# A change to a kernel

A Trainium2 kernel in raw Bass. Each change is traced through the code before it is run; then its result is given, and at the end why.

## The inputs

From the reference program:

~~~python
kernel_name = 'mk_dlrm_tower_d1_rec_r8_d11b2b'
~~~

The reference program's inputs, by name, type and shape:

~~~text
dense_ctx: float32 [512, 16]
ids: int32 [512, 32]
tbl_0: float32 [1000, 16]
tbl_1: float32 [1000, 16]
tbl_2: float32 [1250, 16]
tbl_3: float32 [125000, 16]
tbl_4: float32 [1000, 16]
tbl_5: float32 [125000, 16]
tbl_6: float32 [1250, 16]
tbl_7: float32 [125000, 16]
tbl_8: float32 [1000, 16]
tbl_9: float32 [125000, 16]
tbl_10: float32 [125000, 16]
tbl_11: float32 [125000, 16]
tbl_12: float32 [125000, 16]
tbl_13: float32 [12500, 16]
tbl_14: float32 [125000, 16]
tbl_15: float32 [1000, 16]
tbl_16: float32 [12500, 16]
tbl_17: float32 [1000, 16]
tbl_18: float32 [1000, 16]
tbl_19: float32 [1250, 16]
tbl_20: float32 [1000, 16]
tbl_21: float32 [1000, 16]
tbl_22: float32 [1250, 16]
tbl_23: float32 [1000, 16]
tbl_24: float32 [1250, 16]
tbl_25: float32 [1000, 16]
tbl_26: float32 [1250, 16]
tbl_27: float32 [12500, 16]
tbl_28: float32 [1000, 16]
tbl_29: float32 [12500, 16]
tbl_30: float32 [12500, 16]
tbl_31: float32 [12500, 16]
W_top1: float32 [208, 512]
b_top1: float32 [512]
W_top2: float32 [512, 256]
b_top2: float32 [256]
W_top3: float32 [256, 1]
L0_rec_W0: float32 [32, 32, 64]
L0_rec_W1: float32 [32, 64, 64]
L0_rec_W2: float32 [32, 64, 64]
~~~

## The kernel

This version passes the check below.

~~~python
from contextlib import ExitStack
import concourse.bass as bass
from concourse import mybir
F32 = mybir.dt.float32
I32 = mybir.dt.int32
ALU = mybir.AluOpType
ACT = mybir.ActivationFunctionType
AX = mybir.AxisListType
BATCH, FIELDS, DIM = 512, 32, 16
HID = 64
P = 128
TILES = BATCH // P
TCOLS = DIM * P
CH = 512
PC = 2 * CH
KT = FIELDS * HID // P
GR = 4
UNIT = 2
UPJ = KT // UNIT
L0U = 2
DENSE = 16
HOT = ((18, 20, 22, 24), (19, 21, 23, 25), (0, 2), (17, 26), (1,))
HP, HOT_C = 125, 10
HOT_TABLES = [t for group in HOT for t in group]
COLD = [t for t in range(FIELDS) if t not in HOT_TABLES]
def hot_place(t):
    return 2 * DIM * (t % 8 // 2), t // 8, t % 2
assert all(len({hot_place(t)[0] for t in group}) == len(group) for group in HOT)
TOP1, TOP2 = 512, 256
M1, M2 = TOP1 // P, TOP2 // P
X0ROWS = FIELDS + DIM
MADE = 2
TRANSPOSE_AT = 6
ZR = 4
PZR = 2
JOBS = ("L1a", "L0b", "L2a", "L1b", "L0c", "L2b")
POOL_UNITS = {"L1a": 2, "L2a": 2, "L1b": 2, "L2b": 2}
POOL_UNITS_LAST = {"L1a": 3, "L2a": 2, "L1b": 2, "L2b": 2}
POOL_AT = {0: (), 1: (5,), 2: (4, 7), 3: (3, 5, 7)}
FIRST = 16
BETWEEN = 3
GATHERS = {"L1a": range(FIRST, FIELDS), "L2a": range(0), "L1b": range(0, 10), "L2b": range(10, FIRST)}
GRANULES = {1: (0, 1, 2, 3), 2: (2, 3, 0, 1)}
def layer(job):
    return int(job[1])
class Counts:
    def __init__(self, last):
        self.last = last
        self.jobs = [j for j in JOBS if not (last and j == "L0c")]
        self.share = POOL_UNITS_LAST if last else POOL_UNITS
        self.dve, self.pool, self.mm, at, pat, mat = {}, {}, {}, 0, 0, 0
        self.dve_ends, self.pool_ends = [], []
        for j in self.jobs:
            self.dve[j], self.pool[j] = at, pat
            self.mm[j] = mat
            if layer(j) == 0:
                self.dve_ends += [mat + n + 1 for n in range(L0U)]
                mat += L0U + 1
            else:
                for pos in range(UPJ):
                    (self.pool_ends if pos in POOL_AT[self.share[j]] else self.dve_ends).append(mat + pos + 1)
                mat += UPJ
            at += L0U if layer(j) == 0 else UPJ - self.share[j]
            pat += self.share.get(j, 0)
        self.dve_units, self.pool_units, self.mm_units = at, pat, mat
    def pool_at(self, job):
        return POOL_AT[self.share[job]]
    def units(self, job):
        n = {True: 0, False: 0}
        for pos in range(UPJ):
            on_pool = pos in self.pool_at(job)
            yield pos, GRANULES[layer(job)][pos // 2], pos % 2, on_pool, n[on_pool]
            n[on_pool] += 1
    def job_number(self, job, i):
        return 6 * i + 2 + self.jobs.index(job)
    def dve_before(self, job, i):
        return L0U + i * BODY.dve_units + self.dve[job]
    def pool_before(self, job, i):
        return i * BODY.pool_units + self.pool[job]
    def used(self, job, i, granule):
        return self.mm_before(job, i) + 2 * GRANULES[layer(job)].index(granule) + 2
    def job_end(self, job, i):
        n = L0U if layer(job) == 0 else UPJ - self.share[job]
        return self.dve_before(job, i) + n, self.pool_before(job, i) + self.share.get(job, 0)
    def mm_before(self, job, i):
        return L0U + 1 + i * BODY.mm_units + self.mm[job]
    def mm_end(self, job, i):
        return self.mm_before(job, i) + (L0U + 1 if layer(job) == 0 else UPJ)
    def mm_when_free(self, job, n, on_pool, i):
        mine, before, ring = (self.pool_ends, BODY.pool_ends, PZR) if on_pool else (self.dve_ends, BODY.dve_ends, ZR)
        u = (self.pool if on_pool else self.dve)[job] + n - ring
        off = mine[u] if u >= 0 else max(before[u] - BODY.mm_units, -L0U)
        return L0U + 1 + i * BODY.mm_units + off
BODY, LAST = Counts(False), Counts(True)
assert BODY.dve_units % ZR == 0 and BODY.pool_units % PZR == 0
assert sorted(t for ts in GATHERS.values() for t in ts) == list(range(FIELDS))
def pair_of(job, i):
    return 2 * i + "abc".index(job[2])
def program(nc, dense_ctx, ids, tables, w_top1, b_top1, w_top2, b_top2, w_top3, w0, w1, w2, out):
    ctx = ExitStack()
    with ctx:
        def sb(name, shape, dt=F32):
            return ctx.enter_context(nc.sbuf_tensor(name, shape, dt))
        def sem(name):
            return ctx.enter_context(nc.semaphore(name))
        x0_dram = nc.dram_tensor("x0_dram", (TILES, X0ROWS, TCOLS), F32)
        w0_h2 = nc.dram_tensor("w0_h2", (FIELDS, 2 * FIELDS, HID), F32)
        w0_m2 = nc.dram_tensor("w0_m2", (X0ROWS, FIELDS, HID), F32)
        idx0 = sb("idx0", [P, FIELDS], I32)
        idx = sb("idx", [P, FIELDS], I32)
        emb = sb("emb", [P, FIELDS * DIM])
        dctx = sb("dctx", [P, DENSE])
        ident = sb("ident", [P, P])
        x0t = sb("x0t", [P, 4, P])
        rep = sb("rep", [P, PC])
        shf = sb("shf", [P, 4, PC])
        bc = sb("bc", [P, 6, GR, PC])
        z = sb("z", [P, ZR, UNIT, PC])
        pz = sb("pz", [P, PZR, UNIT, PC])
        z16 = sb("z16", [P, PC])
        xdup = sb("xdup", [P, 2, PC])
        xs = sb("xs", [P, 2, CH])
        zp = sb("zp", [P, 3, 2, P])
        zin = sb("zin", [P, 3, P])
        dense_t = sb("dense_t", [DENSE, P])
        h1 = sb("h1", [P, M1, P])
        h2 = sb("h2", [P, M2, P])
        yrow = sb("yrow", [1, P])
        w0s = sb("w0s", [P, 4, HID])
        w16s = sb("w16s", [P, HID])
        w0a = pz[:, 1, 0, 0:4 * HID].rearrange("p (t k) -> p t k", k=HID)
        w0b = pz[:, 1, 0, 4 * HID:8 * HID].rearrange("p (t k) -> p t k", k=HID)
        w16a = pz[0:DIM, 1, 0, 8 * HID:9 * HID]
        w16b = pz[0:DIM, 1, 0, 9 * HID:10 * HID]
        bc_flat = bc.rearrange("p s t c -> p (s t c)")
        used = 0
        def borrow(words):
            nonlocal used
            used += words
            assert used <= 6 * GR * PC
            return bc_flat[0:HP, used - words:used]
        ids_bc = borrow(P * FIELDS).bitcast(I32).rearrange("p (b t) -> p b t", t=FIELDS)
        row_no = borrow(2 * HOT_C).bitcast(I32).rearrange("p (k c) -> p k c", k=2)
        hot_c = {t: tables[t].shape[0] // HP for t in HOT_TABLES}
        assert all(tables[t].shape[0] == HP * c and c <= HOT_C for t, c in hot_c.items())
        hot_sizes = sorted(set(hot_c.values()))
        assert len(hot_sizes) <= 2
        hot_rows = {t: borrow(c * DIM).rearrange("p (c d) -> p c d", d=DIM) for t, c in hot_c.items()}
        odd_words = sum(c for t, c in hot_c.items() if t % 2) * 2 * DIM
        hot_odd = borrow(odd_words).rearrange("p (c d) -> p c d", d=2 * DIM)
        odd_at = {}
        for t in HOT_TABLES:
            if t % 2:
                odd_at[t] = sum(hot_c[u] for u in odd_at)
        onehot = {t: borrow(c * P).rearrange("p (c b) -> p c b", b=P) for t, c in hot_c.items()}
        used += GR * P
        assert used <= 6 * GR * PC
        pick = bc_flat[:, used - GR * P:used]
        wl = sb("wl", [P, 2, KT, HID])
        wt1 = sb("wt1", [P, 3, TOP1])
        wt1d = sb("wt1d", [DENSE, TOP1])
        wt2 = sb("wt2", [P, M1, TOP2])
        wt3 = sb("wt3", [P, M2])
        bt1 = sb("bt1", [P, M1])
        bt2 = sb("bt2", [P, M2])
        y_ps = ctx.enter_context(nc.psum_tensor("y_ps", [P, 2, CH], F32))
        x_ps = ctx.enter_context(nc.psum_tensor("x_ps", [P, 2, PC], F32))
        t_ps = ctx.enter_context(nc.psum_tensor("t_ps", [P, 4, P], F32))
        m_ps = ctx.enter_context(nc.psum_tensor("m_ps", [P, 4, P], F32))
        hot_ps = [m_ps[:, :, :], y_ps[:, 1, :].rearrange("p (q b) -> p q b", b=P)]
        ids_loaded = sem("ids_loaded")
        ids0_loaded = sem("ids0_loaded")
        ids1_loaded = sem("ids1_loaded")
        dctx_loaded = sem("dctx_loaded")
        ids_spread = sem("ids_spread")
        hot_loaded = [sem(f"hot_loaded{n}") for n in range(len(HOT))]
        hot_zeroed = sem("hot_zeroed")
        numbered = sem("numbered")
        onehot_made = sem("onehot_made")
        hot_mm = sem("hot_mm")
        hot_shifted = sem("hot_shifted")
        hot_summed = sem("hot_summed")
        gathered = sem("gathered")
        x0_transposed = sem("x0_transposed")
        x0t_ready = sem("x0t_ready")
        x0_stored = sem("x0_stored")
        l0_loaded = [sem(f"l0_loaded{n}") for n in range(L0U)]
        l0_first = [sem(f"l0_first{t}") for t in range(4)]
        rep_loaded = sem("rep_loaded")
        pick_ready = sem("pick_ready")
        repeated = sem("repeated")
        first_made = sem("first_made")
        bc_loaded = [sem(f"bc_loaded{n}") for n in range(6)]
        z_made = sem("z_made")
        z16_made = sem("z16_made")
        pz_made = sem("pz_made")
        x_ready = sem("x_ready")
        xdup_ready = sem("xdup_ready")
        xs_ready = sem("xs_ready")
        dsum_done = sem("dsum_done")
        zin_ready = sem("zin_ready")
        h1_mm = sem("h1_mm")
        h1_ready = sem("h1_ready")
        h2_mm = sem("h2_mm")
        h2_ready = sem("h2_ready")
        y_mm = sem("y_mm")
        contracted = sem("contracted")
        y_copied = sem("y_copied")
        y_stored = sem("y_stored")
        dense_transposed = sem("dense_transposed")
        dense_ready = sem("dense_ready")
        zeroed = sem("zeroed")
        ident_ready = sem("ident_ready")
        w0_copied = sem("w0_copied")
        w0_loaded = sem("w0_loaded")
        w0_summed = sem("w0_summed")
        w_loaded = sem("w_loaded")
        wt_loaded = sem("wt_loaded")
        def bc_slot(pair_parity, granule):
            return granule + (4 * pair_parity if granule < 2 else 0)
        def bc_count(job, i, granule):
            second = "abc".index(job[2])
            return 32 * (i + 1) if granule < 2 else 32 * (2 * i + second + 1)
        def parity(job):
            return "abc".index(job[2]) % 2
        made_inc = 32 // (2 * GR)
        zero_list = [zp[:], zin[:], z16[:], w16s[:]]
        block = ctx.enter_context(nc.Block())
        @block.sync
        def _(sp):
            def load_l0(base, loaded=[l0_loaded[t // UNIT] for t in range(4)], rep_loaded=l0_loaded[0]):
                sp.dma_start(rep[:, :], bass.AP(x0_dram, base, [[0, 4], [TCOLS, FIELDS], [1, PC]])).then_inc(rep_loaded, 16)
                for t in range(4):
                    if t == UNIT:
                        sp.dma_start(z16[0:DIM, :], bass.AP(x0_dram, base + DIM * TCOLS, [[TCOLS, DIM], [1, PC]])).then_inc(loaded[t], 16)
                    sp.dma_start(shf[:, t, :], bass.AP(x0_dram, base + 4 * t * TCOLS,
                                                       [[TCOLS, 4], [TCOLS, FIELDS], [1, PC]])).then_inc(loaded[t], 16)
            def load_bc(base, half, granule):
                slot = bc_slot(half, granule)
                for j in range(2):
                    sp.dma_start(bc[HID * j:HID * (j + 1), slot, :, :],
                                 bass.AP(x0_dram, base + j * TCOLS if j else base, [[0, HID], [2 * TCOLS, GR], [1, PC]])).then_inc(bc_loaded[slot], 16)
            def start(tile, half, granule=0):
                return tile * (X0ROWS * TCOLS) + (half * PC + 2 * GR * granule * TCOLS)
            sp.dma_start(idx0[:, :], ids[0:P, :]).then_inc(ids0_loaded, 16)
            sp.dma_start(ids_bc, bass.AP(ids.tensor, 0, [[0, HP], [FIELDS, P], [1, FIELDS]])).then_inc(ids_spread, 16)
            for n, group in enumerate(HOT):
                for t in group:
                    sp.dma_start(hot_rows[t], tables[t].rearrange("(p c) d -> p c d", p=HP)).then_inc(hot_loaded[n], 16)
            sp.dma_start(idx[:, :], ids[P:2 * P, :]).then_inc(ids1_loaded, 16)
            sp.dma_start(w0_h2[:, 0:FIELDS, :], w0).then_inc(w0_copied, 16)
            sp.dma_start(w0_h2[:, FIELDS:2 * FIELDS, :], w0).then_inc(w0_copied, 16)
            sp.dma_start(w0_m2[0:FIELDS, :, :], w0).then_inc(w0_copied, 16)
            sp.dma_start(w0_m2[FIELDS:X0ROWS, :, :], w0[0:DIM, :, :]).then_inc(w0_copied, 16)
            for n, w in enumerate((w1, w2)):
                for j in range(2):
                    sp.dma_start(wl[HID * j:HID * (j + 1), n, :, :],
                                 w.rearrange("(t j) h k -> j h t k", j=2)[j]).then_inc(w_loaded, 16)
            sp.wait_ge(w0_copied, 4 * 16)
            for j in range(4):
                rows = slice(FIELDS * j, FIELDS * (j + 1))
                sp.dma_start(w0a[rows, :, :], bass.AP(w0_h2, j * HID, [[(2 * FIELDS + 1) * HID, FIELDS], [4 * HID, 4], [1, HID]])).then_inc(w0_loaded, 16)
                sp.dma_start(w0b[rows, :, :], bass.AP(w0_m2, j * FIELDS * HID, [[(FIELDS + 1) * HID, FIELDS], [4 * FIELDS * HID, 4], [1, HID]])).then_inc(w0_loaded, 16)
            sp.dma_start(w16a, bass.AP(w0_h2, DIM * HID, [[(2 * FIELDS + 1) * HID, DIM], [1, HID]])).then_inc(w0_loaded, 16)
            sp.dma_start(w16b, bass.AP(w0_m2, DIM * FIELDS * HID, [[(FIELDS + 1) * HID, DIM], [1, HID]])).then_inc(w0_loaded, 16)
            for c in range(2):
                sp.dma_start(wt1[HID * c:HID * (c + 1), :, :], w_top1[0:3 * HID, :].rearrange("(l k) n -> k l n", l=3)).then_inc(wt_loaded, 16)
            sp.dma_start(wt1d[:, :], w_top1[3 * HID:3 * HID + DENSE, :]).then_inc(wt_loaded, 16)
            sp.dma_start(wt2[:, :, :], w_top2.rearrange("(t p) n -> p t n", p=P)).then_inc(wt_loaded, 16)
            with nc.allow_non_contiguous_dma(reason="a few hundred words, once"):
                sp.dma_start(wt3[:, :], w_top3.rearrange("(t p) o -> p (t o)", p=P)).then_inc(wt_loaded, 16)
                sp.dma_start(bt1[:, :], b_top1.rearrange("(t p) -> p t", p=P)).then_inc(wt_loaded, 16)
                sp.dma_start(bt2[:, :], b_top2.rearrange("(t p) -> p t", p=P)).then_inc(wt_loaded, 16)
            sp.wait_ge(x0_stored, 2 * 16)
            sp.wait_ge(zeroed, 1 + len(zero_list))
            load_l0(start(0, 0), l0_first, rep_loaded)
            for g in range(4):
                if g != MADE:
                    load_bc(start(0, 0, g), 0, g)
            sp.wait_ge(repeated, 2 * GR)
            def body(i, c):
                sp.wait_ge(contracted, c.mm_before("L1a", i))
                sp.dma_start(dctx[:, :], dense_ctx[bass.ds(i * P, P), :]).then_inc(dctx_loaded, 16)
                load_l0(start(i, 1))
                load_bc(start(i, 1, 0), 1, 0)
                load_bc(start(i, 1, 1), 1, 1)
                if not c.last:
                    sp.wait_ge(gathered, 16 * (len(COLD) + FIELDS * (i + 1)))
                    sp.dma_start(idx[:, :], ids[bass.ds((i + 2) % TILES * P, P), :]).then_inc(ids_loaded, 16)
                for g in (2, 3):
                    sp.wait_ge(contracted, c.used("L2a", i, g))
                    load_bc(start(i, 1, g), 1, g)
                if c.last:
                    return
                sp.wait_ge(x0_stored, 2 * 16 * (i + 2))
                load_l0(start(i + 1, 0))
                sp.wait_ge(contracted, c.mm_end("L2a", i))
                load_bc(start(i + 1, 0, 0), 0, 0)
                load_bc(start(i + 1, 0, 1), 0, 1)
                for g in (2, 3):
                    sp.wait_ge(contracted, c.used("L2b", i, g))
                    load_bc(start(i + 1, 0, g), 0, g)
            with sp.Fori(0, TILES - 1) as i:
                body(i, BODY)
            body(TILES - 1, LAST)
            sp.wait_ge(y_stored, 16 * (TILES + 1))
        @block.gpsimd
        def _(pool):
            pool.memset(ident[:, :], 0.0).then_inc(zeroed, 1)
            for t in zero_list:
                pool.memset(t, 0.0).then_inc(zeroed, 1)
            pool.memset(xs[:, 1, :], 0.0).then_inc(xs_ready, 1)
            pool.memset(dense_t[:, :], 0.0).then_inc(dense_ready, 1)
            pool.wait_ge(zeroed, 1)
            pool.affine_select(out=ident[:, :], in_=ident[:, :], compare_op=ALU.not_equal, fill=1.0,
                               base=0, pattern=[[-1, P]], channel_multiplier=1).then_inc(ident_ready, 1)
            for k, c in enumerate(hot_sizes):
                pool.iota(row_no[:, k, 0:c], pattern=[[1, c]], base=0, channel_multiplier=c).then_inc(numbered, 1)
            def gather(ts, idx=idx):
                for t in ts:
                    pool.indirect_dma_start(out=emb[:, DIM * t:DIM * (t + 1)], out_offset=None, in_=tables[t],
                                            in_offset=bass.IndirectOffsetOnAxis(ap=idx[:, t:t + 1], axis=0)).then_inc(gathered, 16)
            pool.wait_ge(hot_zeroed, 1)
            pool.wait_ge(ids0_loaded, 16)
            gather(COLD, idx0)
            pool.wait_ge(ids1_loaded, 16)
            pool.wait_ge(x0_transposed, 1)
            gather(range(FIRST))
            def body(i, c):
                for job in ("L1a", "L2a", "L1b", "L2b"):
                    src = layer(job) - 1
                    if c.share[job]:
                        pool.wait_ge(xdup_ready, 2 * pair_of(job, i) + src + 1)
                    for _, g, half, on_pool, n in c.units(job):
                        if not on_pool:
                            continue
                        slot = (c.pool[job] + n) % PZR
                        bslot = bc_slot(parity(job), g)
                        if n == 1 and not c.last:
                            if job == "L1b":
                                pool.wait_ge(ids_loaded, 16 * (i + 1))
                                pool.wait_ge(x0_transposed, i + 2)
                        pool.wait_ge(bc_loaded[bslot], bc_count(job, i, g))
                        pool.wait_ge(contracted, c.mm_when_free(job, n, True, i))
                        pool.tensor_tensor(out=pz[:, slot, :, :],
                                           in0=xdup[:, src, None, :].broadcast_to([P, UNIT, PC]),
                                           in1=bc[:, bslot, UNIT * half:UNIT * (half + 1), :], op=ALU.mult).then_inc(pz_made, 1)
                        if n == 0 and job == "L1a" and not c.last:
                            gather(GATHERS[job][:BETWEEN])
                    if c.last:
                        continue
                    if job[2] == "a":
                        gather(GATHERS[job][BETWEEN if job == "L1a" else 0:])
                    else:
                        with pool.If(i < TILES - 2):
                            gather(GATHERS[job])
            with pool.Fori(0, TILES - 1) as i:
                body(i, BODY)
            body(TILES - 1, LAST)
        @block.vector
        def _(dve):
            def l0_units(p, slot0, free):
                for n in range(L0U):
                    dve.wait_ge(l0_loaded[n], 3 * 16 * p)
                    dve.wait_ge(contracted, free[n])
                    dve.tensor_tensor(out=z[:, (slot0 + n) % ZR, :, :], in0=rep[:, None, :].broadcast_to([P, UNIT, PC]),
                                      in1=shf[:, UNIT * n:UNIT * (n + 1), :], op=ALU.mult).then_inc(z_made, 1)
                dve.tensor_tensor(out=z16[0:DIM, :], in0=rep[0:DIM, :], in1=z16[0:DIM, :], op=ALU.mult).then_inc(z16_made, 1)
            def dsum(number, par, lay, pr):
                dve.wait_ge(xs_ready, number + 1)
                dve.tensor_reduce(out=zp[:, lay, pr, :], in_=xs[:, par, :].rearrange("p (d b) -> p b d", b=P),
                                  op=ALU.add, axis=AX.X).then_inc(dsum_done, 1)
            def zadd(lay, number, mlps):
                dve.wait_ge(dsum_done, number + 1)
                if mlps is not None:
                    dve.wait_ge(h1_mm, mlps)
                dve.tensor_tensor(out=zin[:, lay, :], in0=zp[:, lay, 0, :], in1=zp[:, lay, 1, :], op=ALU.add).then_inc(zin_ready, 1)
            for area in (emb[:, :], hot_odd, hot_ps[0], hot_ps[1]):
                dve.memset(area, 0.0).then_inc(hot_zeroed, 1)
            dve.wait_ge(numbered, len(hot_sizes))
            dve.wait_ge(ids_spread, 16)
            for t in HOT_TABLES:
                k, c = hot_sizes.index(hot_c[t]), hot_c[t]
                dve.tensor_tensor(out=onehot[t], in0=ids_bc[:, None, :, t].broadcast_to([HP, c, P]),
                                  in1=row_no[:, k, 0:c, None].broadcast_to([HP, c, P]), op=ALU.is_equal).then_inc(onehot_made, 1)
            dve.wait_ge(zeroed, 1 + len(zero_list))
            dve.wait_ge(w0_loaded, 10 * 16)
            dve.tensor_copy(w0s[0:FIELDS, 0, :], w0a[0:FIELDS, 0, :]).then_inc(w0_summed, 1)
            dve.tensor_tensor(out=w0s[0:FIELDS, 1:4, :], in0=w0a[0:FIELDS, 1:4, :], in1=w0b[0:FIELDS, 1:4, :], op=ALU.add).then_inc(w0_summed, 1)
            for j in range(1, 4):
                rows = slice(FIELDS * j, FIELDS * (j + 1))
                dve.tensor_tensor(out=w0s[rows, :, :], in0=w0a[rows, :, :], in1=w0b[rows, :, :], op=ALU.add).then_inc(w0_summed, 1)
            dve.tensor_tensor(out=w16s[0:DIM, :], in0=w16a, in1=w16b, op=ALU.add).then_inc(w0_summed, 1)
            dve.wait_ge(ident_ready, 1)
            dve.memset(pick, 0.0).then_inc(pick_ready, 1)
            dve.wait_ge(pick_ready, 1)
            dve.tensor_copy(pick[0:FIELDS, :].rearrange("m (r n) -> m r n", n=HID),
                            ident[0:FIELDS, 2 * GR * MADE:2 * GR * (MADE + 1), None].broadcast_to([FIELDS, 2 * GR, HID])).then_inc(pick_ready, 1)
            dve.wait_ge(hot_mm, len(HOT))
            dve.tensor_copy(x0t[:, :, :], hot_ps[0]).then_inc(hot_summed, 1)
            dve.wait_ge(hot_summed, 1)
            dve.tensor_tensor(out=x0t[:, :, :], in0=x0t[:, :, :], in1=hot_ps[1], op=ALU.add).then_inc(hot_summed, 1)
            dve.wait_ge(hot_summed, 2)
            dve.wait_ge(x0_transposed, 1)
            dve.tensor_tensor(out=x0t[:, :, :], in0=x0t[:, :, :], in1=t_ps[:, :, :], op=ALU.add).then_inc(x0t_ready, 1)
            dve.wait_ge(rep_loaded, 16)
            for t in range(4):
                dve.wait_ge(l0_first[t], 16 * (2 if t == UNIT else 1))
                if t == UNIT:
                    dve.tensor_tensor(out=z16[0:DIM, :], in0=rep[0:DIM, :], in1=z16[0:DIM, :], op=ALU.mult).then_inc(z16_made, 1)
                dve.tensor_tensor(out=z[:, t // UNIT, t % UNIT, :], in0=rep[:, :], in1=shf[:, t, :],
                                  op=ALU.mult).then_inc(z_made if t % UNIT else first_made, 1)
            dsum(1, 0, 0, 0)
            def body(i, c):
                def units(job, hooks):
                    if layer(job) == 0:
                        l0_units(pair_of(job, i), L0U + c.dve[job], [c.mm_when_free(job, n, False, i) for n in range(L0U)])
                        return
                    src = layer(job) - 1
                    dve.wait_ge(x_ready, 2 * pair_of(job, i) + src + 1)
                    for _, g, half, on_pool, n in c.units(job):
                        if on_pool:
                            continue
                        if n in hooks:
                            hooks[n]()
                        bslot = bc_slot(parity(job), g)
                        dve.wait_ge(bc_loaded[bslot], bc_count(job, i, g))
                        dve.wait_ge(contracted, c.mm_when_free(job, n, False, i))
                        dve.tensor_tensor(out=z[:, (L0U + c.dve[job] + n) % ZR, :, :],
                                          in0=x_ps[:, src, None, :].broadcast_to([P, UNIT, PC]),
                                          in1=bc[:, bslot, UNIT * half:UNIT * (half + 1), :], op=ALU.mult).then_inc(z_made, 1)
                def sums(job, lay, pr, mlps=None):
                    def run():
                        number = c.job_number(job, i)
                        dsum(number, c.jobs.index(job) % 2, lay, pr)
                        if mlps is not None:
                            zadd(lay, number, mlps)
                    return run
                def sums_before():
                    dsum(6 * i + 1, 1, 2, 1)
                    zadd(2, 6 * i + 1, None)
                units("L1a", {3: sums_before})
                units("L0b", {})
                units("L2a", {2: sums("L1a", 1, 0), 5: sums("L0b", 0, 1, i + 1)})
                units("L1b", {3: sums("L2a", 2, 0)})
                if not c.last:
                    units("L0c", {})
                    units("L2b", {2: sums("L1b", 1, 1, i + 1), 5: sums("L0c", 0, 0)})
                else:
                    units("L2b", {3: sums("L1b", 1, 1, i + 1)})
                    sums("L2b", 2, 1, i + 1)()
            with dve.Fori(0, TILES - 1) as i:
                body(i, BODY)
            body(TILES - 1, LAST)
        @block.scalar
        def _(act):
            def spread(bank, src):
                for dst, done in ((x_ps, x_ready), (xdup, xdup_ready)):
                    for c in range(2):
                        for half in range(2):
                            op = act.activation(dst[HID * half:HID * (half + 1), src, CH * c:CH * (c + 1)],
                                                y_ps[HID * c:HID * (c + 1), bank, :], ACT.Relu)
                    op.then_inc(done, 1)
            def keep(bank, par):
                act.activation(xs[:, par, :], y_ps[:, bank, :], ACT.Relu).then_inc(xs_ready, 1)
            def copy_x0(tile):
                act.wait_ge(x0_transposed, tile + 1)
                act.activation(x0t[:, :, :], t_ps[:, :, :], ACT.Copy).then_inc(x0t_ready, 1)
            def store_x0(tile):
                act.wait_ge(x0t_ready, tile + 1)
                for row, quarters in ((0, 4), (FIELDS, 2)):
                    dst = bass.AP(x0_dram, tile * (X0ROWS * TCOLS) + row * TCOLS, [[P, P], [8 * TCOLS, quarters], [1, P]])
                    act.dma_start(dst, x0t[:, 0:quarters, :]).then_inc(x0_stored, 16)
            def evac(i, c, job):
                number = c.job_number(job, i)
                par = c.jobs.index(job) % 2
                act.wait_ge(contracted, c.mm_end(job, i))
                if layer(job) < 2:
                    spread(par, layer(job))
                act.wait_ge(dsum_done, number - 1)
                keep(par, par)
            def top1(n):
                act.wait_ge(h1_mm, n + 1)
                for m in range(M1):
                    op = act.activation(h1[:, m, :], m_ps[:, m, :], ACT.Relu, bias=bt1[:, m:m + 1])
                op.then_inc(h1_ready, 1)
            def top2(n):
                act.wait_ge(h2_mm, n + 1)
                for m in range(M2):
                    op = act.activation(h2[:, m, :], m_ps[:, m, :], ACT.Relu, bias=bt2[:, m:m + 1])
                op.then_inc(h2_ready, 1)
            def top3(n, block_row):
                act.wait_ge(y_mm, n + 1)
                act.activation(yrow[:, :], m_ps[0:1, 0, :], ACT.Copy).then_inc(y_copied, 1)
                act.wait_ge(y_copied, n + 1)
                act.dma_start(out[bass.ds(block_row * P, P), :].rearrange("b o -> o b"), yrow[:, :]).then_inc(y_stored, 16)
            act.wait_ge(hot_zeroed, 2)
            for n, group in enumerate(HOT):
                act.wait_ge(hot_loaded[n], 16 * len(group))
                for t in group:
                    if t % 2:
                        act.activation(hot_odd[:, odd_at[t]:odd_at[t] + hot_c[t], DIM:2 * DIM], hot_rows[t], ACT.Copy).then_inc(hot_shifted, 1)
            store_x0(0)
            act.wait_ge(zeroed, 1 + len(zero_list))
            act.wait_ge(wt_loaded, 7 * 16)
            def keep_repeat(h):
                act.wait_ge(repeated, h + 1)
                cols = slice(CH * (h % 2), CH * (h % 2 + 1))
                act.activation(bc[:, bc_slot(0, MADE), h // 2, cols], x_ps[:, 1, cols], ACT.Copy).then_inc(bc_loaded[bc_slot(0, MADE)], made_inc)
            for h in range(6):
                keep_repeat(h)
            act.wait_ge(contracted, L0U + 1)
            keep(0, 0)
            spread(0, 0)
            for h in (6, 7):
                keep_repeat(h)
            def body(i, c):
                evac(i, c, "L1a")
                top1(i)
                evac(i, c, "L0b")
                top2(i)
                if not c.last:
                    act.wait_ge(x0_stored, 2 * 16 * (i + 1))
                    copy_x0(i + 1)
                    store_x0(i + 1)
                evac(i, c, "L2a")
                top3(i, (i + TILES - 1) % TILES)
                act.wait_ge(dense_transposed, i + 1)
                act.wait_ge(h1_mm, i + 1)
                act.activation(dense_t[:, :], m_ps[0:DENSE, 1, :], ACT.Copy).then_inc(dense_ready, 1)
                evac(i, c, "L1b")
                if not c.last:
                    evac(i, c, "L0c")
                evac(i, c, "L2b")
                act.wait_ge(y_stored, 16 * (i + 1))
            with act.Fori(0, TILES - 1) as i:
                body(i, BODY)
            body(TILES - 1, LAST)
            top1(TILES)
            top2(TILES)
            top3(TILES, TILES - 1)
        @block.tensor
        def _(pe):
            def tile_mms(bank, weights, products, start, stop):
                for c in range(2):
                    op = pe.matmul(y_ps[HID * c:HID * (c + 1), bank, :], weights, products[:, CH * c:CH * (c + 1)],
                                   start=start, stop=stop)
                return op
            def keep_warm(n):
                for _ in range(n):
                    pe.matmul(x_ps[:, 0, 0:CH], ident[:, :], zp[:, 0:2, :, :], start=True, stop=True)
            def l0_job(first, p, slot0, bank):
                for n in range(L0U):
                    pe.wait_ge(z_made, first + n + 1)
                    for t in range(UNIT):
                        op = tile_mms(bank, w0s[:, UNIT * n + t, :], z[:, (slot0 + n) % ZR, t, :], n == 0 and t == 0, False)
                    op.then_inc(contracted, 1)
                pe.wait_ge(z16_made, p + 1)
                tile_mms(bank, w16s[:, :], z16[:, :], False, True).then_inc(contracted, 1)
            def transposes(tile):
                pe.wait_ge(gathered, 16 * (len(COLD) + FIELDS * tile))
                pe.wait_ge(x0t_ready, tile)
                for q in range(4):
                    op = pe.transpose(t_ps[:, q, :], emb[:, P * q:P * (q + 1)], ident[:, :])
                op.then_inc(x0_transposed, 1)
            pe.wait_ge(ident_ready, 1)
            pe.wait_ge(zeroed, 1 + len(zero_list))
            pe.wait_ge(hot_zeroed, 4)
            done = odd = 0
            for n, group in enumerate(HOT):
                done += len(group)
                odd += sum(t % 2 for t in group)
                pe.wait_ge(hot_loaded[n], 16 * len(group))
                if odd:
                    pe.wait_ge(hot_shifted, odd)
                pe.wait_ge(onehot_made, done)
                for c in range(HOT_C):
                    for t in group:
                        if c < hot_c[t]:
                            row, q, upper = hot_place(t)
                            rows = hot_odd[:, odd_at[t] + c, :] if upper else hot_rows[t][:, c, :]
                            width = 2 * DIM if upper else DIM
                            op = pe.matmul(hot_ps[upper][row:row + width, q, :], rows, onehot[t][:, c, :], start=c == 0, stop=c == hot_c[t] - 1)
                op.then_inc(hot_mm, 1)
            transposes(0)
            keep_warm(9)
            pe.wait_ge(w0_summed, 6)
            pe.wait_ge(w_loaded, 4 * 16)
            def repeat(h):
                if h >= 2:
                    pe.wait_ge(bc_loaded[bc_slot(0, MADE)], (h - 1) * made_inc)
                cols = slice(CH * (h % 2), CH * (h % 2 + 1))
                pe.matmul(x_ps[:, 1, cols], pick[:, P * (h // 2):P * (h // 2 + 1)], rep[:, cols], start=True, stop=True).then_inc(repeated, 1)
            def l0_first_tile(t):
                pe.wait_ge(z_made if t % UNIT else first_made, t // UNIT + 1)
                op = tile_mms(0, w0s[:, t, :], z[:, t // UNIT, t % UNIT, :], t == 0, t == 3)
                if t % UNIT:
                    op.then_inc(contracted, 1)
            pe.wait_ge(pick_ready, 2)
            pe.wait_ge(rep_loaded, 16)
            for h in range(3):
                repeat(h)
            l0_first_tile(0)
            repeat(3)
            repeat(4)
            l0_first_tile(1)
            repeat(5)
            pe.wait_ge(z16_made, 1)
            tile_mms(0, w16s[:, :], z16[:, :], False, False).then_inc(contracted, 1)
            l0_first_tile(2)
            l0_first_tile(3)
            repeat(6)
            repeat(7)
            pe.wait_ge(wt_loaded, 7 * 16)
            pe.wait_ge(xdup_ready, 1)
            def mlp1_begin(n):
                pe.wait_ge(zin_ready, 3 * n)
                pe.wait_ge(dense_ready, n + 1)
                for m in range(M1):
                    cols = slice(P * m, P * (m + 1))
                    pe.matmul(m_ps[:, m, :], wt1d[:, cols], dense_t[:, :], start=m == 0, stop=False, skip_group_check=True)
                    for lay in range(2):
                        pe.matmul(m_ps[:, m, :], wt1[:, lay, cols], zin[:, lay, :], start=False, stop=False, skip_group_check=True)
            def mlp1_end(n):
                pe.wait_ge(zin_ready, 3 * n + 1)
                for m in range(M1):
                    op = pe.matmul(m_ps[:, m, :], wt1[:, 2, P * m:P * (m + 1)], zin[:, 2, :], start=False, stop=True, skip_group_check=True)
                op.then_inc(h1_mm, 1)
            def mlp1(n):
                pe.wait_ge(zin_ready, 3 * n + 1)
                pe.wait_ge(dense_ready, n + 1)
                for m in range(M1):
                    cols = slice(P * m, P * (m + 1))
                    for lay in range(3):
                        pe.matmul(m_ps[:, m, :], wt1[:, lay, cols], zin[:, lay, :], start=lay == 0, stop=False)
                    op = pe.matmul(m_ps[:, m, :], wt1d[:, cols], dense_t[:, :], start=False, stop=True)
                op.then_inc(h1_mm, 1)
            def mlp2(n):
                pe.wait_ge(h1_ready, n + 1)
                for m in range(M2):
                    for t in range(M1):
                        op = pe.matmul(m_ps[:, m, :], wt2[:, t, P * m:P * (m + 1)], h1[:, t, :], start=t == 0, stop=t == M1 - 1)
                op.then_inc(h2_mm, 1)
            def mlp3(n):
                pe.wait_ge(h2_ready, n + 1)
                for t in range(M2):
                    op = pe.matmul(m_ps[0:1, 0, :], wt3[:, t:t + 1], h2[:, t, :], start=t == 0, stop=t == M2 - 1)
                op.then_inc(y_mm, 1)
            def dense(i):
                pe.wait_ge(dctx_loaded, 16 * (i + 1))
                pe.wait_ge(y_copied, i + 1)
                pe.transpose(m_ps[0:DENSE, 1, :], dctx[:, :], ident[:, :]).then_inc(dense_transposed, 1)
            def body(i, c):
                def job(name, middle=None, at=4):
                    number = c.job_number(name, i)
                    bank = c.jobs.index(name) % 2
                    pe.wait_ge(xs_ready, number - 1)
                    if layer(name) == 0:
                        l0_job(c.dve_before(name, i), pair_of(name, i), L0U + c.dve[name], bank)
                        return
                    for pos, g, half, on_pool, n in c.units(name):
                        if pos == at and middle:
                            middle()
                        if on_pool:
                            pe.wait_ge(pz_made, c.pool_before(name, i) + n + 1)
                            src = pz[:, (c.pool[name] + n) % PZR, :, :]
                        else:
                            pe.wait_ge(z_made, c.dve_before(name, i) + n + 1)
                            src = z[:, (L0U + c.dve[name] + n) % ZR, :, :]
                        for t in range(UNIT):
                            op = tile_mms(bank, wl[:, layer(name) - 1, GR * g + UNIT * half + t, :], src[:, t, :],
                                          pos == 0 and t == 0, pos == UPJ - 1 and t == UNIT - 1)
                        op.then_inc(contracted, 1)
                job("L1a")
                mlp1(i)
                job("L0b")
                mlp2(i)
                job("L2a", middle=None if c.last else lambda: transposes(i + 1), at=TRANSPOSE_AT)
                mlp3(i)
                job("L1b", middle=lambda: dense(i))
                if not c.last:
                    job("L0c")
                job("L2b", middle=(lambda: mlp1_begin(TILES)) if c.last else None, at=UPJ - 1)
            with pe.Fori(0, TILES - 1) as i:
                body(i, BODY)
            body(TILES - 1, LAST)
            mlp1_end(TILES)
            mlp2(TILES)
            mlp3(TILES)
def kernel(**inputs):
    import numpy as np
    import concourse.bacc as bacc
    from concourse.bass_utils import run_bass_kernel_spmd
    nc = bacc.Bacc("TRN2", target_bir_lowering=False, num_devices=1, dynamic_dma_scratch_size=8192)
    arrays, args = {}, {}
    for name, value in inputs.items():
        a = np.ascontiguousarray(value)
        arrays[f"in_{name}"] = a
        args[name] = nc.dram_tensor(f"in_{name}", a.shape, mybir.dt.from_np(a.dtype), kind="ExternalInput").ap()
    out = nc.dram_tensor("out_0", (BATCH, 1), F32, kind="ExternalOutput").ap()
    program(nc, args["dense_ctx"], args["ids"], [args[f"tbl_{t}"] for t in range(FIELDS)],
            args["W_top1"], args["b_top1"], args["W_top2"], args["b_top2"], args["W_top3"],
            args["L0_rec_W0"], args["L0_rec_W1"], args["L0_rec_W2"], out)
    return run_bass_kernel_spmd(nc, [arrays], core_ids=[0]).results[0]["out_0"]
~~~

## The check

Each version is built for the chip and then run in the instruction-level simulator with its race detector on. The run must end, and the outputs must be finite and agree with the reference within bounds. A version can fail by a data race, a semaphore race, a deadlock, NaN or inf, wrong values, a read of memory that it has not written, or a refusal by the build. The simulator fills memory that was never written with NaN and refuses most reads of bytes that still belong to an earlier tile.

## Change 1, to the kernel above

~~~diff
--- before.py
+++ after.py
@@ -1,4 +1,4 @@
-from contextlib import ExitStack
+from contextlib import ExitStack, nullcontext
 import concourse.bass as bass
 from concourse import mybir
 F32 = mybir.dt.float32
@@ -44,8 +44,8 @@
 def layer(job):
     return int(job[1])
 class Counts:
-    def __init__(self, last):
-        self.last = last
+    def __init__(self, first=False, last=False):
+        self.first, self.last = first, last
         self.jobs = [j for j in JOBS if not (last and j == "L0c")]
         self.share = POOL_UNITS_LAST if last else POOL_UNITS
         self.dve, self.pool, self.mm, at, pat, mat = {}, {}, {}, 0, 0, 0
@@ -72,7 +72,7 @@
             yield pos, GRANULES[layer(job)][pos // 2], pos % 2, on_pool, n[on_pool]
             n[on_pool] += 1
     def job_number(self, job, i):
-        return 6 * i + 2 + self.jobs.index(job)
+        return len(JOBS) * i + 1 + self.jobs.index(job)
     def dve_before(self, job, i):
         return L0U + i * BODY.dve_units + self.dve[job]
     def pool_before(self, job, i):
@@ -91,7 +91,7 @@
         u = (self.pool if on_pool else self.dve)[job] + n - ring
         off = mine[u] if u >= 0 else max(before[u] - BODY.mm_units, -L0U)
         return L0U + 1 + i * BODY.mm_units + off
-BODY, LAST = Counts(False), Counts(True)
+BODY, FIRST_BODY, LAST = Counts(), Counts(first=True), Counts(last=True)
 assert BODY.dve_units % ZR == 0 and BODY.pool_units % PZR == 0
 assert sorted(t for ts in GATHERS.values() for t in ts) == list(range(FIELDS))
 def pair_of(job, i):
@@ -300,17 +300,16 @@
                 for g in (2, 3):
                     sp.wait_ge(contracted, c.used("L2b", i, g))
                     load_bc(start(i + 1, 0, g), 0, g)
-            with sp.Fori(0, TILES - 1) as i:
+            body(0, FIRST_BODY)
+            with sp.Fori(1, TILES - 1) as i:
                 body(i, BODY)
             body(TILES - 1, LAST)
-            sp.wait_ge(y_stored, 16 * (TILES + 1))
+            sp.wait_ge(y_stored, 16 * TILES)
         @block.gpsimd
         def _(pool):
             pool.memset(ident[:, :], 0.0).then_inc(zeroed, 1)
             for t in zero_list:
                 pool.memset(t, 0.0).then_inc(zeroed, 1)
-            pool.memset(xs[:, 1, :], 0.0).then_inc(xs_ready, 1)
-            pool.memset(dense_t[:, :], 0.0).then_inc(dense_ready, 1)
             pool.wait_ge(zeroed, 1)
             pool.affine_select(out=ident[:, :], in_=ident[:, :], compare_op=ALU.not_equal, fill=1.0,
                                base=0, pattern=[[-1, P]], channel_multiplier=1).then_inc(ident_ready, 1)
@@ -352,9 +351,10 @@
                     if job[2] == "a":
                         gather(GATHERS[job][BETWEEN if job == "L1a" else 0:])
                     else:
-                        with pool.If(i < TILES - 2):
+                        with nullcontext() if c.first else pool.If(i < TILES - 2):
                             gather(GATHERS[job])
-            with pool.Fori(0, TILES - 1) as i:
+            body(0, FIRST_BODY)
+            with pool.Fori(1, TILES - 1) as i:
                 body(i, BODY)
             body(TILES - 1, LAST)
         @block.vector
@@ -410,7 +410,7 @@
                     dve.tensor_tensor(out=z16[0:DIM, :], in0=rep[0:DIM, :], in1=z16[0:DIM, :], op=ALU.mult).then_inc(z16_made, 1)
                 dve.tensor_tensor(out=z[:, t // UNIT, t % UNIT, :], in0=rep[:, :], in1=shf[:, t, :],
                                   op=ALU.mult).then_inc(z_made if t % UNIT else first_made, 1)
-            dsum(1, 0, 0, 0)
+            dsum(0, 0, 0, 0)
             def body(i, c):
                 def units(job, hooks):
                     if layer(job) == 0:
@@ -429,27 +429,28 @@
                         dve.tensor_tensor(out=z[:, (L0U + c.dve[job] + n) % ZR, :, :],
                                           in0=x_ps[:, src, None, :].broadcast_to([P, UNIT, PC]),
                                           in1=bc[:, bslot, UNIT * half:UNIT * (half + 1), :], op=ALU.mult).then_inc(z_made, 1)
-                def sums(job, lay, pr, mlps=None):
+                def sums(job, lay, pr, add=False):
                     def run():
                         number = c.job_number(job, i)
                         dsum(number, c.jobs.index(job) % 2, lay, pr)
-                        if mlps is not None:
-                            zadd(lay, number, mlps)
+                        if add:
+                            zadd(lay, number, None if c.first else i)
                     return run
                 def sums_before():
-                    dsum(6 * i + 1, 1, 2, 1)
-                    zadd(2, 6 * i + 1, None)
-                units("L1a", {3: sums_before})
+                    dsum(len(JOBS) * i, 1, 2, 1)
+                    zadd(2, len(JOBS) * i, None)
+                units("L1a", {} if c.first else {3: sums_before})
                 units("L0b", {})
-                units("L2a", {2: sums("L1a", 1, 0), 5: sums("L0b", 0, 1, i + 1)})
+                units("L2a", {2: sums("L1a", 1, 0), 5: sums("L0b", 0, 1, add=True)})
                 units("L1b", {3: sums("L2a", 2, 0)})
                 if not c.last:
                     units("L0c", {})
-                    units("L2b", {2: sums("L1b", 1, 1, i + 1), 5: sums("L0c", 0, 0)})
+                    units("L2b", {2: sums("L1b", 1, 1, add=True), 5: sums("L0c", 0, 0)})
                 else:
-                    units("L2b", {3: sums("L1b", 1, 1, i + 1)})
-                    sums("L2b", 2, 1, i + 1)()
-            with dve.Fori(0, TILES - 1) as i:
+                    units("L2b", {3: sums("L1b", 1, 1, add=True)})
+                    sums("L2b", 2, 1, add=True)()
+            body(0, FIRST_BODY)
+            with dve.Fori(1, TILES - 1) as i:
                 body(i, BODY)
             body(TILES - 1, LAST)
         @block.scalar
@@ -477,22 +478,22 @@
                 act.wait_ge(contracted, c.mm_end(job, i))
                 if layer(job) < 2:
                     spread(par, layer(job))
-                act.wait_ge(dsum_done, number - 1)
+                act.wait_ge(dsum_done, max(number - 1, 1) if c.first else number - 1)
                 keep(par, par)
             def top1(n):
-                act.wait_ge(h1_mm, n + 1)
+                act.wait_ge(h1_mm, n)
                 for m in range(M1):
                     op = act.activation(h1[:, m, :], m_ps[:, m, :], ACT.Relu, bias=bt1[:, m:m + 1])
                 op.then_inc(h1_ready, 1)
             def top2(n):
-                act.wait_ge(h2_mm, n + 1)
+                act.wait_ge(h2_mm, n)
                 for m in range(M2):
                     op = act.activation(h2[:, m, :], m_ps[:, m, :], ACT.Relu, bias=bt2[:, m:m + 1])
                 op.then_inc(h2_ready, 1)
             def top3(n, block_row):
-                act.wait_ge(y_mm, n + 1)
+                act.wait_ge(y_mm, n)
                 act.activation(yrow[:, :], m_ps[0:1, 0, :], ACT.Copy).then_inc(y_copied, 1)
-                act.wait_ge(y_copied, n + 1)
+                act.wait_ge(y_copied, n)
                 act.dma_start(out[bass.ds(block_row * P, P), :].rearrange("b o -> o b"), yrow[:, :]).then_inc(y_stored, 16)
             act.wait_ge(hot_zeroed, 2)
             for n, group in enumerate(HOT):
@@ -516,24 +517,30 @@
                 keep_repeat(h)
             def body(i, c):
                 evac(i, c, "L1a")
-                top1(i)
+                if not c.first:
+                    top1(i)
                 evac(i, c, "L0b")
-                top2(i)
+                if not c.first:
+                    top2(i)
                 if not c.last:
                     act.wait_ge(x0_stored, 2 * 16 * (i + 1))
                     copy_x0(i + 1)
                     store_x0(i + 1)
                 evac(i, c, "L2a")
-                top3(i, (i + TILES - 1) % TILES)
+                if not c.first:
+                    top3(i, i - 1)
                 act.wait_ge(dense_transposed, i + 1)
-                act.wait_ge(h1_mm, i + 1)
+                if not c.first:
+                    act.wait_ge(h1_mm, i)
                 act.activation(dense_t[:, :], m_ps[0:DENSE, 1, :], ACT.Copy).then_inc(dense_ready, 1)
                 evac(i, c, "L1b")
                 if not c.last:
                     evac(i, c, "L0c")
                 evac(i, c, "L2b")
-                act.wait_ge(y_stored, 16 * (i + 1))
-            with act.Fori(0, TILES - 1) as i:
+                if not c.first:
+                    act.wait_ge(y_stored, 16 * i)
+            body(0, FIRST_BODY)
+            with act.Fori(1, TILES - 1) as i:
                 body(i, BODY)
             body(TILES - 1, LAST)
             top1(TILES)
@@ -614,21 +621,21 @@
             pe.wait_ge(wt_loaded, 7 * 16)
             pe.wait_ge(xdup_ready, 1)
             def mlp1_begin(n):
-                pe.wait_ge(zin_ready, 3 * n)
-                pe.wait_ge(dense_ready, n + 1)
+                pe.wait_ge(zin_ready, 3 * n - 1)
+                pe.wait_ge(dense_ready, n)
                 for m in range(M1):
                     cols = slice(P * m, P * (m + 1))
                     pe.matmul(m_ps[:, m, :], wt1d[:, cols], dense_t[:, :], start=m == 0, stop=False, skip_group_check=True)
                     for lay in range(2):
                         pe.matmul(m_ps[:, m, :], wt1[:, lay, cols], zin[:, lay, :], start=False, stop=False, skip_group_check=True)
             def mlp1_end(n):
-                pe.wait_ge(zin_ready, 3 * n + 1)
+                pe.wait_ge(zin_ready, 3 * n)
                 for m in range(M1):
                     op = pe.matmul(m_ps[:, m, :], wt1[:, 2, P * m:P * (m + 1)], zin[:, 2, :], start=False, stop=True, skip_group_check=True)
                 op.then_inc(h1_mm, 1)
             def mlp1(n):
-                pe.wait_ge(zin_ready, 3 * n + 1)
-                pe.wait_ge(dense_ready, n + 1)
+                pe.wait_ge(zin_ready, 3 * n)
+                pe.wait_ge(dense_ready, n)
                 for m in range(M1):
                     cols = slice(P * m, P * (m + 1))
                     for lay in range(3):
@@ -636,25 +643,27 @@
                     op = pe.matmul(m_ps[:, m, :], wt1d[:, cols], dense_t[:, :], start=False, stop=True)
                 op.then_inc(h1_mm, 1)
             def mlp2(n):
-                pe.wait_ge(h1_ready, n + 1)
+                pe.wait_ge(h1_ready, n)
                 for m in range(M2):
                     for t in range(M1):
                         op = pe.matmul(m_ps[:, m, :], wt2[:, t, P * m:P * (m + 1)], h1[:, t, :], start=t == 0, stop=t == M1 - 1)
                 op.then_inc(h2_mm, 1)
             def mlp3(n):
-                pe.wait_ge(h2_ready, n + 1)
+                pe.wait_ge(h2_ready, n)
                 for t in range(M2):
                     op = pe.matmul(m_ps[0:1, 0, :], wt3[:, t:t + 1], h2[:, t, :], start=t == 0, stop=t == M2 - 1)
                 op.then_inc(y_mm, 1)
-            def dense(i):
+            def dense(i, c):
                 pe.wait_ge(dctx_loaded, 16 * (i + 1))
-                pe.wait_ge(y_copied, i + 1)
+                if not c.first:
+                    pe.wait_ge(y_copied, i)
                 pe.transpose(m_ps[0:DENSE, 1, :], dctx[:, :], ident[:, :]).then_inc(dense_transposed, 1)
             def body(i, c):
                 def job(name, middle=None, at=4):
                     number = c.job_number(name, i)
                     bank = c.jobs.index(name) % 2
-                    pe.wait_ge(xs_ready, number - 1)
+                    if not (c.first and name == "L1a"):
+                        pe.wait_ge(xs_ready, number - 1)
                     if layer(name) == 0:
                         l0_job(c.dve_before(name, i), pair_of(name, i), L0U + c.dve[name], bank)
                         return
@@ -672,16 +681,20 @@
                                           pos == 0 and t == 0, pos == UPJ - 1 and t == UNIT - 1)
                         op.then_inc(contracted, 1)
                 job("L1a")
-                mlp1(i)
+                if not c.first:
+                    mlp1(i)
                 job("L0b")
-                mlp2(i)
+                if not c.first:
+                    mlp2(i)
                 job("L2a", middle=None if c.last else lambda: transposes(i + 1), at=TRANSPOSE_AT)
-                mlp3(i)
-                job("L1b", middle=lambda: dense(i))
+                if not c.first:
+                    mlp3(i)
+                job("L1b", middle=lambda: dense(i, c))
                 if not c.last:
                     job("L0c")
                 job("L2b", middle=(lambda: mlp1_begin(TILES)) if c.last else None, at=UPJ - 1)
-            with pe.Fori(0, TILES - 1) as i:
+            body(0, FIRST_BODY)
+            with pe.Fori(1, TILES - 1) as i:
                 body(i, BODY)
             body(TILES - 1, LAST)
             mlp1_end(TILES)
~~~

### Trace

**Step 1. The hunks in order.**
- `nullcontext` is imported. `Counts(first, last)` gains a flag, and `FIRST_BODY` is built.
- `job_number` becomes `6*i + 1 + index`. It feeds the `xs_ready` and `dsum_done` counts.
- sync, gpsimd, vector, scalar and tensor each run `body(0, FIRST_BODY)`, then `Fori(1, 3)`, then LAST.
- sync's final wait becomes `y_stored` 64.
- The gpsimd memsets of `xs[:, 1, :]` and `dense_t` go, with their increments. `pool.If` becomes `nullcontext()` for trip 0.
- vector: `dsum(0, ...)`, no `sums_before` on trip 0, and `zadd` waits on `h1_mm` i.
- scalar: `max(number - 1, 1)` on trip 0. `top1/2/3` are skipped there, their waits drop by one, and the store row is `i - 1`.
- tensor: `mlp1/2/3` are skipped on trip 0 and their counts drop by one. `L1a` of trip 0 loses its `xs_ready` wait, and `dense(i, c)` loses `y_copied` on trip 0.

**Step 2. `xs_ready`.** Only `keep` increments it now. `keep(0,0)` gives 1, trip 0 gives 2..7, trip 1 8..13, trip 2 14..19, and LAST (five jobs) 20..24. Job number k makes it k+1. `dsum(number)` waits for `number + 1`: 1 for number 0, 2 for L1a, and 24 for LAST's L2b (6*3+1+4 = 23). All are reachable and exact.

**Step 3. `dsum_done`.** `dsum(0)` makes 1. L1a makes 2, L0b 3, L2a 4, L1b 5 and L0c 6, and trip 1's `sums_before` (number 6) makes 7. Its `zadd` waits for 7. Trip 0's L0b `zadd` waits for 3 and L1b's for 5. At the end, number 23 makes 24.

**Step 4. Overwriting `xs`.** Number 0 and trip 0's L1a both use parity 0, so L1a's `keep` must come after the reduction that makes `dsum_done` 1. Its plain `number - 1` would be 0, and `max(number - 1, 1)` gives 1. L0b (2) writes half 1, which has no earlier reader. L2a (3) needs number 1 reduced, which is 2, and waits for 2. Trip 1's L1a (7) overwrites L0c (5), needs 6 and waits for 6. LAST's L2b (23, parity 0) overwrites 21, needs 22 and waits for 22. Half 1 is first read by L0b's `dsum`, after L0b's `keep` wrote it, so the removed memset leaves no unwritten read.

**Step 5. `y_ps` bank 0 at the first L1a.** Can tensor overwrite the first L0 sum while scalar still reads it? The `xs_ready` wait is gone. Before the body stands `pe.wait_ge(xdup_ready, 1)`. Scalar runs `keep(0, 0)`, then `spread(0, 0)`, whose last `xdup` activation increments it. The Trainium skill states ScalarE's queue is strict FIFO and that an increment on an engine instruction fires at its completion. The removed wait, `xs_ready` 1, was one the gpsimd memset could meet, so it never guarded `keep`. The `xdup_ready` line closes this.

**Step 6. Later banks.** L0b (2) uses bank 1 and waits for 1. That bank's earlier user is `hot_ps[1]`, which vector read before `hot_summed` 2. Vector waited on that before making the z units that tensor waits for. L2a (3) needs number 1 kept, which is 2, and waits for 2. L1a of trip 1 (7) follows L0c (5): 6 against 6.

**Step 7. `zin_ready`.** Trip 0 makes 1 (L0b) and 2 (L1b). Trip 1 makes 3 (`sums_before`), 4, 5. Trip 2 makes 6, 7, 8, and LAST 9, 10, 11, then 12. `mlp1(1)` waits for 3, `mlp1(3)` for 9, `mlp1_begin(4)` for 11 and `mlp1_end(4)` for 12. Layer 0 and 1 adds of trip i overwrite what `mlp1(i)` reads, and they wait on `h1_mm` i, which is `mlp1(i)`'s count. Trip 0 has no reader. `sums_before` of trip i needs `mlp1(i-1)` done, and vector waited for that in trip i-1. The final layer 2 add waits for 3, `mlp1(3)`'s count.

**Step 8. `dense_t` and `m_ps`.** Without the memset, `dense_ready` is i+1 after trip i. `mlp1(1)` waits for 1, the trip 0 copy of all 16 partitions, and `mlp1_begin(4)` waits for 4. The copy in trip i waits on `h1_mm` i. Trip 0's transpose into `m_ps[0:DENSE, 1, :]` follows the hot sums. Vector's read of `hot_ps[0]` ended before its own `hot_summed` wait, and so before `z_made`, which tensor awaited. `mlp1(1)` then overwrites the bank after `dense_ready` 1, so scalar's copy has finished.

**Step 9. The MLP chain.** `mlp1(1)` → `h1_mm` 1 → `top1(1)` → `h1_ready` 1 → `mlp2(1)` → `h2_mm` 1 → `top2(1)` → `h2_ready` 1 → `mlp3(1)` → `y_mm` 1 → `y_copied` 1 → `dense(1)` waits for 1. After the loops each count reaches 4 and the waits use `TILES` = 4. Rows stored are 0, 1, 2, then 3: four stores, 64, matching sync. `yrow` is rewritten only after `y_stored` 16*i at the end of trip i.

**Step 10. Deadlock in trip 0.** Scalar after L0b waits for `x0_transposed` 2. Tensor reaches it at L2a position 6, needing `xs_ready` 2 and `gathered` for tile 1's 32 tables. gpsimd issued 0..15 earlier and issues 16..31 in L1a. Vector's L2a hooks need `xs_ready` 2 and 3, both given before scalar's wait. Scalar's `dense_transposed` wait follows L2a's `keep`. Tensor's L1b up to position 4 needs `xs_ready` 3 and vector's hook at unit 3, which needs 4 and is already given. No cycle appears.

**Step 11. Peeled ring counts.** FIRST has BODY's jobs and shares, so `mm_before`, `pool_before` and `mm_when_free` at i = 0 are unchanged. The `If` held for trip 0 (0 < 2), so `nullcontext()` issues the same gathers. The loop keeps it for trips 1 and 2. `gathered`, `ids_loaded`, `x0_stored` and `bc_loaded` counts stay the same. LAST already passes plain integers through these helpers.

**Step 12. Builder forms.** `(i - 1) * P` has minimum 0 at i = 1, so the store row stays in bounds. `keep_warm` still reads `zp`, which `zero_list` zeroes.

**Step 13. Weighing.** No certain fault appears. The riskiest access is the first L1a write into `y_ps` bank 0, closed by `pe.wait_ge(xdup_ready, 1)`. Next is L1a's `keep` over `xs[:, 0, :]`, closed by the `max`. The forecast is a pass. The small remaining doubt lies in the builder's handling of the peeled bodies.

Verdict before the run: it passes the check (chance of passing: 91 in 100).

### Result

The version passed the check.

## Why change 1 passed

A near version deadlocked:

~~~text
DeadlockException: Deadlock detected!
simulate(): machine quiescent with 53 timeline(s) still parked — deadlock:
  core 0 I-124: parked on SemWait { wait: SyncWait { sync_type: semaphore, id: 149, ant_name: Some("contracted"), wait_mode: sem_ge_imm, wait_value: Some(16), wait_reg: None }, receive_overhead_ns: 0 }
  core 0 I-1321: parked on SemWait { wait: SyncWait { sync_type: semaphore, id: 149, ant_name: Some("contracted"), wait_mode: sem_ge_imm, wait_value: Some(11), wait_reg: None }, receive_overhead_ns: 8 }
[cut]
~~~

From that version to this one:

~~~diff
--- before.py
+++ after.py
@@ -411,5 +411,5 @@
                 dve.tensor_tensor(out=z[:, t // UNIT, t % UNIT, :], in0=rep[:, :], in1=shf[:, t, :],
                                   op=ALU.mult).then_inc(z_made if t % UNIT else first_made, 1)
-            dsum(1, 0, 0, 0)
+            dsum(0, 0, 0, 0)
             def body(i, c):
                 def units(job, hooks):
~~~

The change drops the Pool memset that gave `xs_ready` one early increment, so every `xs_ready` count had to move down by one. The easiest place to miss was the single `dsum` in front of the vector body. `dsum(0, 0, 0, 0)` runs `dve.wait_ge(xs_ready, number + 1)` with value 1. `keep(0, 0)` supplies that after `contracted` 3, from products already made.

The near version kept `dsum(1, 0, 0, 0)`, which waits for 2. The second `keep` is in L1a's `evac`, after `act.wait_ge(contracted, c.mm_end(job, i))`, 3 + 8 = 11. To reach 11, tensor needs `z_made` increments from the vector body, which stands behind that `dsum`. The three queues wait in a ring, with `contracted` left at 3.

The message prints a wait on `contracted` 11, likely scalar's `evac`, and one on 16, likely sync's `c.used("L2a", 0, 2)` = 14 + 0 + 2, a bystander. It names no engine, and the `xs_ready` wait is not in its uncut part. The one differing line ties them.

The rule comes from the code: a wait value must be reachable by increments that do not themselves depend on that wait. The chip was not run.

The trace in hindsight. The forecast was right. Step 2 decided it: it listed `keep(0,0)` as increment 1 and put `dsum` at "1 for number 0", exactly the value the near version gets wrong. Step 4 adds `max(number - 1, 1)`, which protects `xs[:, 0, :]` until that first reduction is done. Step 10 looked for cycles only in trip 0 and did not trace the `dsum` before it, but step 2's count covers it.

The pass settles in the simulator step 13's doubt about "the builder's handling of the peeled bodies"; the chip is not run.

To carry over. When a dummy increment is removed from a counting semaphore and its waits are renumbered, recount the calls in front of the loop too, and check that each wait's value is supplied by work that does not stand behind that same wait.
